# A change to a kernel

A Trainium2 kernel in raw Bass. Each change is traced through the code before it is run; then its result is given, and at the end why.

## The inputs

From the reference program:

~~~python
kernel_name = 'mk_recurrent_d1_jaxref_r8_5989d0'
_drawn_inputs = setup_inputs
def setup_inputs(seed: int=0):
    np.random.seed(seed)
    _w = jnp.asarray
    def _L0_attn_setup():
        import jax, jax.numpy as jnp
        import numpy as np
        import math
        B, S, DM = (1, 256, 512)
        H, HKV, HD = (32, 8, 128)
        EPS = 1e-06
        NEG_INF = -1e+30
        def _alibi_slopes(n_heads: int) -> np.ndarray:
            start = 2 ** (-2 ** (-(math.log2(n_heads) - 3)))
            return np.array([start * start ** i for i in range(n_heads)], dtype=np.float32)
        def _rmsnorm(t, w):
            tf = t.astype(jnp.float32)
            inv = jax.lax.rsqrt(jnp.mean(tf * tf, axis=-1, keepdims=True) + EPS)
            return (tf * inv * w).astype(t.dtype)
        key = jax.random.key(seed)
        ks = jax.random.split(key, 5)
        std = 0.02
        return {'x': jax.random.normal(ks[0], (B, S, DM), dtype=jnp.float32), 'Wq': jax.random.normal(ks[1], (H * HD, DM), dtype=jnp.float32) * std, 'Wk': jax.random.normal(ks[2], (HKV * HD, DM), dtype=jnp.float32) * std, 'Wv': jax.random.normal(ks[3], (HKV * HD, DM), dtype=jnp.float32) * std, 'Wo': jax.random.normal(ks[4], (H * HD, DM), dtype=jnp.float32).T * (std / math.sqrt(2 * 32)), 'q_norm_w': jnp.ones((HD,), dtype=jnp.float32), 'k_norm_w': jnp.ones((HD,), dtype=jnp.float32)}
    _L0_attn_in = _L0_attn_setup()
    def _L0_ffn_setup():
        import jax, jax.numpy as jnp
        import numpy as np
        ALPHA = 32
        R = 16
        SCALING = ALPHA / R
        key = jax.random.key(seed)
        k1, k2, k3, k4 = jax.random.split(key, 4)
        B_, S, D = (4, 256, 512)
        H, r, O = (8, R, 512)
        x = jax.random.normal(k1, (B_, S, D), dtype=jnp.float32)
        A = jax.random.normal(k2, (H, r, D), dtype=jnp.float32) * 0.02
        Bm = jax.random.normal(k3, (H, O, r), dtype=jnp.float32) * 0.02
        Wr = jax.random.normal(k4, (H, D), dtype=jnp.float32) * 0.02
        br = jnp.zeros((H,), dtype=jnp.float32)
        return {'x': x, 'A': A, 'B': Bm, 'Wr': Wr, 'br': br}
    _L0_ffn_in = _L0_ffn_setup()
    _d = {'L0_attn_x': _L0_attn_in['x'], 'L0_attn_Wq': _L0_attn_in['Wq'], 'L0_attn_Wk': _L0_attn_in['Wk'], 'L0_attn_Wv': _L0_attn_in['Wv'], 'L0_attn_Wo': _L0_attn_in['Wo'], 'L0_attn_q_norm_w': _L0_attn_in['q_norm_w'], 'L0_attn_k_norm_w': _L0_attn_in['k_norm_w'], 'L0_ffn_A': _L0_ffn_in['A'], 'L0_ffn_B': _L0_ffn_in['B'], 'L0_ffn_Wr': _L0_ffn_in['Wr'], 'L0_ffn_br': _L0_ffn_in['br']}
    _x0 = _d['L0_attn_x']
    _d['L0_attn_x'] = jax.random.normal(jax.random.fold_in(jax.random.key(seed), 1), (2, 512, 512), dtype=_x0.dtype)
    del _x0
    return _d
def setup_inputs(seed=0):
    import zlib
    import numpy as np
    out = dict(_drawn_inputs(seed))
    spreads = {'L0_attn_q_norm_w': (1.0, 0.6), 'L0_attn_k_norm_w': (1.0, 0.6), 'L0_ffn_br': (0.0, 0.8)}
    factors = {'L0_attn_Wq': 8.0,
     'L0_attn_Wk': 8.0,
     'L0_attn_Wv': 8.0,
     'L0_attn_Wo': 8.0,
     'L0_ffn_A': 8.0,
     'L0_ffn_B': 8.0,
     'L0_ffn_Wr': 8.0}
    for name, (base, spread) in spreads.items():
        noise = np.random.default_rng([zlib.crc32(name.encode()), seed]).standard_normal(out[name].shape)
        drawn = base * np.exp(spread * noise) if base else spread * noise
        out[name] = jnp.asarray(drawn.astype(out[name].dtype))
    for name, factor in factors.items():
        out[name] = (out[name] * factor).astype(out[name].dtype)
    return out
~~~

## The kernel

This version passes the check below. Parts that the changes do not touch are left out, as marked.

~~~python
from contextlib import ExitStack
import numpy as np
import concourse.bass as bass
from concourse import mybir
F32 = mybir.dt.float32
F32R = mybir.dt.float32r
ALU = mybir.AluOpType
ACT = mybir.ActivationFunctionType
AX = mybir.AxisListType
P = 128
BATCH, SEQ, DM = 2, 512, 512
HEADS, GROUPS, HD = 32, 8, 128
HPG = HEADS // GROUPS
QB = SEQ // P
BLOCKS = BATCH * QB
UNITS = GROUPS * BLOCKS
KC = DM // P
QW = HPG * HD
NORMED = HPG + 1
QK = NORMED * HD
QKV = QK + HD
# ... lines 22 to 29 left out
BY_PE = BLOCKS - 2
SILU_SLOT = 4
# ... lines 32 to 38 stand in the diff
C_FACTOR = C_SLOPE + HEADS
C_END = C_FACTOR + GROUPS * NORMED
def constants():
# ... lines 42 to 45 left out
    c[:, C_IDENT:C_DIST] = np.eye(P)
    d = np.arange(P)[:, None] + (SEQ - P) - np.arange(SEQ)[None, :]
    c[:, C_DIST:C_SLOPE] = np.where(d < 0, MASKED, d)
    c[:, C_SLOPE:C_FACTOR] = slopes
    f = np.full((GROUPS, NORMED), math.sqrt(HD))
    f[:, :HPG] = -1.0 / slopes.astype(np.float64).reshape(GROUPS, HPG)
    c[:, C_FACTOR:] = f.reshape(1, -1)
    return c
def counter(per_unit):
    n = len(per_unit)
    def value(g, t, e):
        return g * sum(per_unit) + (t // n) * sum(per_unit) + sum(per_unit[:t % n]) + e
    return value
ONE = counter([1] * BLOCKS)
TWO = counter([2] * BLOCKS)
# ... lines 61 to 68 stand in the diff
def keys_of(t):
    return t % QB + 1
def build(nc, x, wqkv, wo, aw, bt, br, qkw, consts, y):
    with ExitStack() as ctx:
        def sb(name, shape, dt=F32):
            return ctx.enter_context(nc.sbuf_tensor(name, [P, *shape], dt))
        def psum(name, shape):
            return ctx.enter_context(nc.psum_tensor(name, [P, *shape], F32))
        def sem(name):
            return ctx.enter_context(nc.semaphore(name))
        cst = sb("cst", [C_END])
        ident = cst[:, C_IDENT:C_DIST]
        qkw_sb = sb("qkw_sb", [2])
        br_sb = sb("br_sb", [EXPERTS])
        x_sb = sb("x_sb", [BLOCKS, DM])
        xt_hi, xt_lo = (sb(f"xt_{p}", [KC, BLOCKS * P], F32R) for p in ("hi", "lo"))
        w_raw = sb("w_raw", [KC, QKV])
        w_hi, w_lo = (sb(f"w_{p}", [KC, QKV], F32R) for p in ("hi", "lo"))
# ... lines 87 to 89 left out
        qk_norm = sb("qk_norm", [NORMED, HD])
# ... lines 91 to 93 left out
        k_hi, k_lo = (sb(f"k_{p}", [BATCH, SEQ], F32R) for p in ("hi", "lo"))
        v_hi, v_lo = (sb(f"v_{p}", [BATCH, QB, HD], F32R) for p in ("hi", "lo"))
        probs = sb("probs", [HPG, SEQ])
        squared = sb("squared", [QUADS, 2, QB * HPG // 2 * QUAD])
        turning = nc.dram_tensor("turning", (2, QUADS, P, SEQ), F32, kind="Internal").ap()
        moved = [x_sb[:, n * QB:(n + 1) * QB, :].rearrange("p q (s n) -> p q s n", s=2) for n in range(2)]
        pt_hi, pt_lo = (sb(f"pt_{p}", [QB, HPG * P], F32R) for p in ("hi", "lo"))
        bt_hi, bt_lo = pt_hi[:, QB - 1, :], pt_lo[:, QB - 1, :]
# ... lines 102 to 122 left out
        low = probs[:, 0:2, 2 * P:4 * P].rearrange("p a (s l) -> p a s l", s=2)
# ... lines 124 to 126 left out
        lt_hi = pt_hi[:, 2, :].rearrange("p (a s n) -> p a s n", a=2, s=2)
        lt_lo = pt_lo[:, 2, :].rearrange("p (a s n) -> p a s n", a=2, s=2)
        bt_raw = gate[:, BLOCKS - 1, :]
        late_probs = squared[:, :, :, :].rearrange("p k s n -> p k (s n)")
# ... lines 131 to 144 stand in the diff
        low_ps = [b[:, :].rearrange("p (s n) -> p s n", s=2) for b in ffn_ps]
        lt_ps = [score_ps[:, b, 0:2 * P].rearrange("p (s n) -> p s n", s=2) for b in (0, 0, 0, 1)]
# ... lines 147 to 151 left out
        w_first = [sem(f"w_first{c}") for c in range(KC)]
# ... lines 153 to 165 left out
        xt_lo_done = sem("xt_lo_done")
# ... lines 167 to 176 left out
        lt_lo_done = sem("lt_lo_done")
# ... lines 178 to 187 left out
        qkv_ready = sem("qkv_ready")
        squares_ready = sem("squares_ready")
# ... lines 190 to 194 left out
        v_lo_ready = sem("v_lo_ready")
        qk_turned = sem("qk_turned")
        qk_hi_ready = sem("qk_hi_ready")
        k_full_ready = sem("k_full_ready")
        qk_lo_ready = sem("qk_lo_ready")
        scores_ready = sem("scores_ready")
        scores_taken = sem("scores_taken")
        biased_ready = sem("biased_ready")
# ... lines 203 to 209 left out
        pt_hi_ready = sem("pt_hi_ready")
        pt_lo_by_pool = sem("pt_lo_by_pool")
        pt_lo_by_dve = sem("pt_lo_by_dve")
# ... lines 213 to 216 left out
        acc_ready = sem("acc_ready")
# ... lines 218 to 223 left out
        def pipeline(eng, slot):
            with eng.Fori(0, GROUPS - 1) as g:
                for t in range(3, BLOCKS + 3):
                    slot(g, t, GROUPS)
            for t in range(3, BY_PE):
                slot(GROUPS - 1, t, 1)
        def here(t, left):
            return 0 <= t < BLOCKS * left
# ... lines 232 to 238 stand in the diff
            return moved[t % 2][:, :, :, j * P // 2:(j + 1) * P // 2]
        def by_quad(part, j):
            return part[:, j, :].rearrange("p (a s n) -> p a s n", a=QUADS, s=2)
# ... lines 242 to 248 left out
        def _(sp):
            def load_x(t):
                sp.dma_start(x_sb[:, t, :], x[t * P:(t + 1) * P, :]).then_inc(x_loaded[t], 16)
            def load_w(c):
                sp.dma_start(w_raw[:, c, :], wqkv[0:1, :, c * QKV:(c + 1) * QKV].rearrange("a p n -> p (a n)")).then_inc(w_first[c], 16)
            load_x(0)
            load_w(0)
            sp.dma_start(ident, consts[:, C_IDENT:C_DIST]).then_inc(ident_loaded, 16)
            load_x(1)
            for c in range(1, KC):
                load_w(c)
            load_x(2)
            sp.dma_start(aw_raw, aw.rearrange("p (c n) -> p c n", c=KC)).then_inc(ffn_loaded, 16)
            sp.dma_start(cst[:, C_DIST:C_END], consts[:, C_DIST:C_END]).then_inc(small_loaded, 16)
# ... lines 263 to 270 left out
            def move_probs(g, t):
                i, to = t % QB, moved[t % 2]
# ... lines 273 to 282 left out
            def next_w(g, chunks):
                sp.wait_ge(w_lo_done, g * KC + KC)
                for c in chunks:
                    sp.dma_start(w_raw[:, c, :], wqkv[bass.ds(g + 1, 1), :, c * QKV:(c + 1) * QKV].rearrange("a p n -> p (a n)")).then_inc(w_loaded, 16)
# ... lines 287 to 290 left out
            def slot(g, t, left):
                if here(t, left):
# ... lines 293 to 297 left out
                if left == 1 and t == 3:
                    sp.wait_ge(w_lo_done, GROUPS * KC)
                    sp.dma_start(w_raw[:, :, :].rearrange("p c n -> p (c n)").rearrange("p (t n) -> p t n", n=DM),
                                 x[0:(BLOCKS - 2) * P, :].rearrange("(t p) n -> p t n", p=P)).then_inc(x_again, 16)
                    sp.wait_ge(wo_lo_done, GROUPS * HPG)
# ... lines 303 to 317 left out
        def _(pool):
            nc.gpsimd.memset(minus_half[:, :], -0.5).then_inc(half_set, 1)
            nc.gpsimd.memset(squares[:, :, HD:HD + 1], HD * RMS_EPS).then_inc(eps_set, 1)
            nc.gpsimd.memset(acc[:, :, :], 0.0).then_inc(acc_ready, 1)
# ... lines 322 to 325 left out
            def split_w(group, chunks=range(KC)):
                for c in chunks:
                    pool.wait_ge(w_hi_done, group * KC + (c + 1))
                    nc.gpsimd.tensor_tensor(w_lo[:, c, :], w_raw[:, c, :], w_hi[:, c, :].bitcast(F32),
                                            ALU.subtract).then_inc(w_lo_done, 1)
            def split_wo(group, heads):
                for h in heads:
                    pool.wait_ge(wo_hi_done, group * HPG + (h + 1))
                    nc.gpsimd.tensor_tensor(wo_lo[:, h, :], wo_raw[:, h, :], wo_hi[:, h, :].bitcast(F32),
                                            ALU.subtract).then_inc(wo_lo_done, 1)
            def inverse_rms(g, u):
                pool.wait_ge(sums_ready, ONE(g, u, 1))
                nc.gpsimd.tensor_tensor(inv_rms[:, :], sums[:, :], minus_half[:, 0:NORMED],
                                        ALU.pow).then_inc(inv_rms_ready, 1)
                pool.wait_ge(inv_rms_ready, ONE(g, u, 1))
                pool.wait_ge(factor_set, g + (u // BLOCKS + 1))
# ... lines 342 to 351 stand in the diff
                pool.wait_ge(gated_ready, m + 1)
                nc.gpsimd.tensor_tensor(acc[:, m, :], acc[:, m, :], x_late[m], ALU.add).then_inc(y_ready, 1)
# ... lines 354 to 358 left out
            def slot(g, t, left):
                w_due = t % BLOCKS in (5, 6) and here(t - t % BLOCKS + BLOCKS, left)
                if here(t + 1, left):
                    inverse_rms(g, t + 1)
                if w_due and t % BLOCKS == 6:
                    split_w(g + 1, range(EARLY_W, KC))
                if t % BLOCKS == 2 and here(t, left) and t > 2:
                    split_wo(g + t // BLOCKS, range(0, HPG))
                if here(t - 1, left):
# ... lines 368 to 370 left out
            def end(g):
                inverse_rms(g, BLOCKS - 1)
                turned_lo(g, BY_PE - 1)
# ... lines 374 to 394 left out
            slot(0, 2, GROUPS)
            pipeline(pool, slot)
            end(GROUPS - 1)
        @block.scalar
        def _(act):
            def split_w(group, chunks):
                if 0 in chunks:
                    act.wait_ge(w_loaded, group * 16 * KC)
# ... lines 403 to 412 left out
                for h in heads:
                    nc.scalar.activation(wo_hi[:, h, :], wo_raw[:, h, :], ACT.Copy).then_inc(wo_hi_done, 1)
# ... lines 415 to 421 stand in the diff
                for b in range(2):
                    nc.scalar.activation(route[:, b, :], logits[:, b, :], ACT.Exp, bias=logit_max[:, b:b + 1], scale=-1.0,
# ... lines 424 to 432 left out
            def exponentials(g, t, heads):
                n = keys_of(t) * P
                for h in heads:
                    act.wait_ge(biased_ready, PER_HEAD(g, t, h + 1))
                    nc.scalar.activation(probs[:, h, 0:n], probs[:, h, 0:n], ACT.Exp, bias=neg_max[:, h:h + 1],
                                         scale=-1.0, accum_out=total[:, h:h + 1]).then_inc(exp_ready, 1)
            def normalize_probs(g, t, heads, to=probs):
                n = keys_of(t) * P
                act.wait_ge(recip_ready, TWO(g, t, heads[0] // 2 + 1))
                for h in heads:
                    nc.scalar.activation(to[:, h, 0:n], probs[:, h, 0:n], ACT.Copy,
                                         scale=recip[:, h:h + 1]).then_inc(probs_ready, 1)
            def mixed_hi(g, u, left):
                act.wait_ge(mix_ready, ONE(g, u, 1))
# ... lines 447 to 453 stand in the diff
                if ui == 0:
                    nc.scalar.activation(k_full[:, :], k_ps, ACT.Copy, scale=qkw_sb[:, 1:2]).then_inc(k_full_ready, 1)
                nc.scalar.activation(k_hi[:, b, ui * P:(ui + 1) * P], k_ps, ACT.Copy, scale=qkw_sb[:, 1:2]).then_inc(qk_hi_ready, 1)
            def square_qk(g, u):
                act.wait_ge(qkv_ready, ONE(g, u, 1))
                nc.scalar.activation(squares[:, :, 0:HD], qkv_flat[:, 0:QK].rearrange("p (h d) -> p h d", h=NORMED),
                                     ACT.Square).then_inc(squares_ready, 1)
            def value_hi(g, u):
                nc.scalar.activation(v_hi[:, u // QB % BATCH, u % QB, :], v_ps, ACT.Copy).then_inc(v_hi_ready, 1)
            def moved_hi(g, t):
                act.wait_ge(probs_moved, MOVED(g, t, 32))
                if t > 0:
                    act.wait_ge(mix_ready, ONE(g, t, 0))
                for j in range(t % QB + 1):
                    nc.scalar.activation(by_quad(pt_hi, j), moved_block(t, j), ACT.Copy).then_inc(pt_hi_ready, 1)
            def turned_hi(t, n):
                act.wait_ge(probs_turned, last_turns(t) + n + 1)
                if n == 0:
                    act.wait_ge(mix_ready, ONE(GROUPS - 1, t, 0))
                nc.scalar.activation(pt_hi[:, n, :], turn_bank(n), ACT.Copy).then_inc(pt_hi_ready, 1)
            def slot(g, t, left):
                w_due = t % BLOCKS in (5, 6) and here(t - t % BLOCKS + BLOCKS, left)
                wo_due = t % BLOCKS == 2 and here(t, left) and t > 2
                if here(t + 1, left):
                    square_qk(g, t + 1)
# ... lines 479 to 492 stand in the diff
                if here(t, left):
                    normalize_probs(g, t, range(2, HPG))
                if w_due and t % BLOCKS == 6:
# ... lines 496 to 505 stand in the diff
                    gates()
            def end(g):
# ... lines 508 to 510 left out
                exponentials(g, before, range(0, 2))
                moved_hi(g, before - 1)
                for pair in range(2):
                    act.wait_ge(probs_written[pair], WRITTEN(g, before, 0))
                normalize_probs(g, before, range(0, 2), late_probs)
                exponentials(g, before, range(2, HPG))
                act.wait_ge(out_ready, ONE(g, before - 3, 1))
                mixed_hi(g, before - 2, 1)
                turned_qk_hi(g, last)
                normalize_probs(g, before, range(2, HPG), late_probs)
                exponentials(g, last, range(0, 2))
                mixed_hi(g, before - 1, 1)
                normalize_probs(g, last, range(0, 2))
                for n in range(keys_of(before)):
                    turned_hi(before, n)
                exponentials(g, last, range(2, HPG))
                normalize_probs(g, last, range(2, HPG))
                mixed_hi(g, before, 1)
                for n in range(keys_of(last)):
# ... lines 530 to 533 left out
            split_first_w(range(1, KC))
# ... lines 535 to 549 left out
            turned_qk_hi(0, 0)
# ... lines 551 to 553 left out
            exponentials(0, 0, range(0, 2))
            keep_gate_in(0)
            exponentials(0, 0, range(2, HPG))
            normalize_probs(0, 0, range(0, 2))
            turned_qk_hi(0, 1)
# ... lines 559 to 569 left out
            exponentials(0, 1, range(0, 2))
            route_exp(3)
            exponentials(0, 1, range(2, HPG))
            normalize_probs(0, 1, range(0, 2))
            turned_qk_hi(0, 2)
# ... lines 575 to 582 left out
            moved_hi(0, 0)
            slot(0, 2, GROUPS)
            pipeline(act, slot)
            end(GROUPS - 1)
        @block.vector
        def _(dve):
            nc.vector.memset(aw_hi[:, 0, :].bitcast(F32), 0.0).then_inc(aw_zeroed, 1)
            nc.vector.memset(aw_hi[:, 1:KC, :].bitcast(F32), 0.0).then_inc(aw_zeroed, 1)
            nc.vector.memset(aw_lo.bitcast(F32), 0.0).then_inc(aw_zeroed, 1)
            def moments_of(t):
                dve.wait_ge(x_loaded[t], 16)
                nc.vector.bn_stats(bn[:, t, :], x_sb[:, t, :]).then_inc(bn_done, 1)
# ... lines 595 to 598 left out
            def normalize_x(t):
                dve.wait_ge(rstd_done, t + 1)
                nc.vector.tensor_scalar(x_sb[:, t, :], x_sb[:, t, :], moments[:, t, 0:1], rstd[:, t:t + 1],
                                        ALU.subtract, ALU.mult).then_inc(xn_done, 1)
            def split_first_w(c):
                dve.wait_ge(w_hi_done, c + 1)
                dve.wait_ge(w_lo_done, c)
                nc.vector.tensor_tensor(w_lo[:, c, :], w_raw[:, c, :], w_hi[:, c, :].bitcast(F32),
                                        ALU.subtract).then_inc(w_lo_done, 1)
# ... lines 608 to 614 stand in the diff
                for b in range(2):
                    nc.vector.tensor_tensor_reduce(logits[:, b, :], low_ps[p % 2][:, b, LOW:LOW + EXPERTS], br_sb[:, :],
# ... lines 617 to 627 left out
            def turned_low_lo(p):
                dve.wait_ge(lt_hi_done, p + 1)
                nc.vector.tensor_tensor(lt_lo[:, p % 2, :, :], lt_ps[p], lt_hi[:, p % 2, :, :].bitcast(F32),
                                        ALU.subtract).then_inc(lt_lo_done, 1)
            def set_slope(g, t):
                if t > 0:
                    dve.wait_ge(biased_ready, PER_HEAD(g, t, 0))
                col = (g + t // BLOCKS) * HPG
                nc.vector.tensor_copy(slope[:, :], cst[:, bass.ds(col + C_SLOPE, HPG)]).then_inc(slope_set, 1)
                dve.wait_ge(slope_set, g + (t // BLOCKS + 1))
            def set_factor(g, u):
                if u > 0:
                    dve.wait_ge(inv_ready, ONE(g, u, 0))
                col = (g + u // BLOCKS) * NORMED
                nc.vector.tensor_copy(factor[:, :], cst[:, bass.ds(col + C_FACTOR, NORMED)]).then_inc(factor_set, 1)
            def bias(g, t, h, at_end=False):
                n = keys_of(t) * P
                dve.wait_ge(scores_ready, PER_HEAD(g, t, h + 1))
                if t > 0 and h % 2 == 0 and not at_end:
# ... lines 647 to 653 stand in the diff
                nc.vector.reciprocal(recip[:, h:h + 2], total[:, h:h + 2]).then_inc(recip_ready, 1)
            def square_probs(g, t, h):
                n = keys_of(t) * P
                dve.wait_ge(probs_ready, PER_HEAD(g, t, h + 2))
# ... lines 658 to 671 stand in the diff
                                                   op0=ALU.mult, op1=ALU.subtract).then_inc(qk_lo_ready, 1)
                dve.wait_ge(qk_hi_ready, TWO(g, u, 2))
                nc.vector.scalar_tensor_tensor(out=k_lo[:, b, ks], in0=k_ps, scalar=qkw_sb[:, 1:2], in1=k_hi[:, b, ks].bitcast(F32),
                                               op0=ALU.mult, op1=ALU.subtract).then_inc(qk_lo_ready, 1)
            def mixed_lo(g, u, left):
                dve.wait_ge(o_hi_ready, ONE(g, u, 1))
                nc.vector.tensor_tensor(o_part(o_lo, u, left), mixed(u, left), o_part(o_hi, u, left).bitcast(F32),
                                        ALU.subtract).then_inc(o_lo_ready, 1)
            def square_sums(g, u):
                dve.wait_ge(squares_ready, ONE(g, u, 1))
                if u == 0:
                    dve.wait_ge(eps_set, 1)
                nc.vector.tensor_reduce(sums[:, :], squares[:, :, :], AX.X, ALU.add).then_inc(sums_ready, 1)
            def value_lo(g, u):
                b, ui = u // QB % BATCH, u % QB
                dve.wait_ge(v_hi_ready, ONE(g, u, 1))
                nc.vector.tensor_tensor(v_lo[:, b, ui, :], v_ps, v_hi[:, b, ui, :].bitcast(F32), ALU.subtract).then_inc(v_lo_ready, 1)
            def normalize_qk(g, u):
# ... lines 690 to 700 stand in the diff
                                        ALU.subtract).then_inc(pt_lo_by_dve, 1)
            def add_out(g, u):
                m = u % BLOCKS
                dve.wait_ge(out_ready, ONE(g, u, 1))
                nc.vector.tensor_tensor(acc[:, m, :], out_ps[:, :], acc[:, m, :], ALU.add).then_inc(acc_ready, 1)
            def last_y(m, k, share, cols):
                dve.wait_ge(rest_ready, m - (BLOCKS - 2) + 1)
                dve.wait_ge(out_ready, ONE(GROUPS - 1, BLOCKS - 2, k + 1))
                nc.vector.tensor_tensor(acc[:, m, cols], share, gate[:, m, cols], ALU.mult).then_inc(share_gated, 1)
# ... lines 710 to 743 stand in the diff
                bias(g, before, 1)
                square_sums(g, last)
                value_lo(g, last)
                reciprocals(g, before, 0)
                bias(g, before, 2)
                bias(g, before, 3)
                normalize_qk(g, last)
                reciprocals(g, before, 2)
                add_out(g, before - 3)
                mixed_lo(g, before - 2, 1)
                turned_qk_lo(g, last)
                add_out(g, before - 2)
                bias(g, last, 0, at_end=True)
                bias(g, last, 1, at_end=True)
                mixed_lo(g, before - 1, 1)
                reciprocals(g, last, 0)
                turned_lo(before, 0)
                bias(g, last, 2, at_end=True)
                bias(g, last, 3, at_end=True)
                for n in range(1, keys_of(before)):
# ... lines 764 to 767 left out
                for n in range(keys_of(last)):
                    turned_lo(last, n)
                last_y(before, 0, out_ps[:, :], slice(0, DM))
                mixed_lo(g, last, 1)
                for k, cols in enumerate(halves):
                    last_y(last, k + 1, score_ps[:, k, 0:DM // 2], cols)
# ... lines 774 to 783 left out
            nc.vector.tensor_tensor(aw_lo[:, :, 0:LOW + EXPERTS], aw_raw[:, :, :], aw_hi[:, :, 0:LOW + EXPERTS].bitcast(F32),
                                    ALU.subtract).then_inc(ffn_lo_done, 1)
            moments_of(2)
            square_sums(0, 0)
# ... lines 788 to 790 left out
            set_factor(0, 0)
            set_slope(0, 0)
            normalize_qk(0, 0)
# ... lines 794 to 796 left out
            nc.vector.tensor_tensor(bt_lo, bt_raw, bt_hi.bitcast(F32), ALU.subtract).then_inc(ffn_lo_done, 1)
# ... lines 798 to 803 left out
            square_sums(0, 1)
# ... lines 805 to 808 left out
            turned_qk_lo(0, 0)
            normalize_qk(0, 1)
            bias(0, 0, 0)
            bias(0, 0, 1)
# ... lines 813 to 815 left out
            bias(0, 0, 2)
            bias(0, 0, 3)
# ... lines 818 to 821 left out
            turned_qk_lo(0, 1)
# ... lines 823 to 826 left out
            square_probs(0, 0, 0)
            square_sums(0, 2)
            value_lo(0, 2)
            turned_x_lo(6)
            normalize_qk(0, 2)
            turned_x_lo(7)
            router_logits(2)
            square_probs(0, 0, 2)
            bias(0, 1, 0)
            bias(0, 1, 1)
            scale_low(2)
            router_logits(3)
            bias(0, 1, 2)
            bias(0, 1, 3)
            reciprocals(0, 1, 0)
            scale_low(3)
            turned_qk_lo(0, 2)
# ... lines 844 to 846 left out
            square_probs(0, 1, 0)
            square_probs(0, 1, 2)
            dve.wait_ge(acc_ready, 1)
            slot(0, 2, GROUPS)
            pipeline(dve, slot)
            end(GROUPS - 1)
        @block.tensor
        def _(pe):
# ... lines 855 to 858 left out
            def project(g, t, chunks=range(KC)):
                m = t % BLOCKS
                rows = slice(m * P, (m + 1) * P)
                if 0 in chunks:
                    if t > 0:
                        pe.wait_ge(qk_norm_ready, ONE(g, t - 1, 1))
                        pe.wait_ge(v_lo_ready, ONE(g, t - 1, 1))
                    if t < 2:
                        pe.wait_ge(xt_lo_done, t + 1)
                for c in chunks:
                    if m == 0:
                        pe.wait_ge(w_lo_done, (g + t // BLOCKS) * KC + (c + 1))
                    for bank, lo, hi in ((0, 0, QW), (1, QW, QKV)):
                        last = three(qkv_ps[:, bank, 0:hi - lo], xt_hi[:, c, rows], xt_lo[:, c, rows],
                                     w_hi[:, c, lo:hi], w_lo[:, c, lo:hi], c == 0, c == KC - 1)
                    if m == BLOCKS - 1 and c < EARLY_W:
                        last.then_inc(w_left, 1)
                if KC - 1 in chunks:
                    last.then_inc(qkv_ready, 1)
            def turn_x(t):
# ... lines 879 to 892 stand in the diff
                    pe.wait_ge(ffn_lo_done, 1)
                if p >= 2:
                    pe.wait_ge(gate_in_kept, p + 1)
                pe.wait_ge(xt_lo_done, 2 * p + 2)
                for b in range(2):
                    rows = slice((2 * p + b) * P, (2 * p + b + 1) * P)
                    for c in range(KC):
                        last = three(low_ps[p % 2][:, b, :], xt_hi[:, c, rows], xt_lo[:, c, rows],
                                     aw_hi[:, c, :], aw_lo[:, c, :], c == 0, c == KC - 1)
                last.then_inc(low_done, 1)
# ... lines 903 to 911 stand in the diff
            def gate_in(t):
                if t == 0:
                    pe.wait_ge(ffn_lo_done, 2)
                pe.wait_ge(lt_lo_done, t // 2 + 1)
                if t in (2, 3):
                    pe.wait_ge(gate_in_kept, t - 1)
                elif t == 6:
                    pe.wait_ge(gate_in_kept, 6)
                elif t == 7:
# ... lines 921 to 924 left out
            def scores(g, t, h):
                n, hs, b = keys_of(t) * P, slice(h * HD, (h + 1) * HD), t // QB % BATCH
                if h == 0:
# ... lines 928 to 938 stand in the diff
                    last = three(out, q_hi[:, hs], q_lo[:, hs], k_hi[:, b, 0:n], k_lo[:, b, 0:n], True, True)
                last.then_inc(scores_ready, 1)
# ... lines 941 to 954 stand in the diff
                    pe.wait_ge(probs_ready, PER_HEAD(GROUPS - 1, t, HPG))
                if t == BY_PE and n == 1:
                    pe.wait_ge(v_lo_ready, ONE(GROUPS - 1, BLOCKS - 1, 1))
                if t == BY_PE and n == 2:
                    pe.wait_ge(qk_lo_ready, K_AND_Q_LO(GROUPS - 1, BLOCKS, 0))
                for h in range(HPG):
                    tr = pe.transpose(turn_bank(n)[:, h * P:(h + 1) * P], source[:, h, n * P:(n + 1) * P], ident)
                tr.then_inc(probs_turned, 1)
            def mix(g, u, left):
                i, b = u % QB, u // QB % BATCH
                pe.wait_ge(v_lo_ready, ONE(g, u, 1))
                if u > 0:
# ... lines 967 to 977 stand in the diff
                pe.wait_ge(o_lo_ready, ONE(g, u, 1))
                pe.wait_ge(acc_ready, 1 + ONE(g, u - 1, 1))
                for h in range(HPG):
                    if u % BLOCKS == 0:
                        pe.wait_ge(wo_lo_done, (g + u // BLOCKS) * HPG + (h + 1))
                    last = three(out_ps[:, :], o_hi[:, h, :], o_lo[:, h, :], wo_hi[:, h, :], wo_lo[:, h, :], h == 0, h == HPG - 1)
                last.then_inc(out_ready, 1)
            def last_out(g, u):
                pe.wait_ge(o_lo_ready, ONE(g, u, 1))
                pe.wait_ge(biased_ready, PER_HEAD(g, u, HPG))
                for k, cols in enumerate(halves):
                    for h in range(HPG):
                        last = three(score_ps[:, k, 0:DM // 2], o_hi[:, h, :], o_lo[:, h, :],
                                     wo_hi[:, h, cols], wo_lo[:, h, cols], h == 0, h == HPG - 1)
# ... lines 992 to 1004 stand in the diff
                    turn_q(g, t + 1)
                    turn_k(g, t + 1)
                if here(t + 2, left):
                    project(g, t + 2)
            def end(g):
                before, last = BLOCKS - 2, BLOCKS - 1
                scores(g, before, 0)
                scores(g, before, 1)
                mix(g, before - 2, 1)
                scores(g, before, 2)
                scores(g, before, 3)
                out(g, before - 3)
                turn_q(g, last)
                turn_k(g, last)
                out(g, before - 2)
                scores(g, last, 0)
                scores(g, last, 1)
                mix(g, before - 1, 1)
                for n in range(keys_of(before)):
                    turn_probs(before, n)
                scores(g, last, 2)
                scores(g, last, 3)
# ... lines 1027 to 1031 left out
                for n in range(2, keys_of(last)):
# ... lines 1033 to 1037 left out
            for _ in range(WARMING):
                pe.matmul(score_ps[:, 0, 0:AW], zeros[:, 0:P], zeros, start=True, stop=True)
# ... lines 1040 to 1043 left out
            project(0, 0, range(2, KC))
# ... lines 1045 to 1048 left out
            project(0, 1, range(2, KC))
            turn_low(0)
            turn_q(0, 0)
            turn_k(0, 0)
# ... lines 1053 to 1055 left out
            scores(0, 0, 0)
            scores(0, 0, 1)
            gate_in(0)
            scores(0, 0, 2)
            scores(0, 0, 3)
            turn_q(0, 1)
            turn_k(0, 1)
            project(0, 2, range(0, 2))
            turn_low(1)
            project(0, 2, range(2, KC))
# ... lines 1066 to 1071 left out
            scores(0, 1, 0)
            scores(0, 1, 1)
            low_ranks(3)
            turn_q(0, 2)
            turn_k(0, 2)
            scores(0, 1, 2)
            scores(0, 1, 3)
            project(0, 3, range(0, 2))
            turn_low(2)
            project(0, 3, range(2, KC))
# ... lines 1082 to 1087 left out
            slot(0, 2, GROUPS)
            pipeline(pe, slot)
            end(GROUPS - 1)
def kernel(L0_attn_x, L0_attn_Wq, L0_attn_Wk, L0_attn_Wv, L0_attn_Wo, L0_attn_q_norm_w, L0_attn_k_norm_w,
# ... lines 1092 to 1094 left out
    def by_group(w, heads):
        return np.asarray(w).reshape(GROUPS, heads * HD, KC, P).transpose(0, 3, 2, 1)
    wqkv = np.concatenate([by_group(L0_attn_Wq, HPG), by_group(L0_attn_Wk, 1), by_group(L0_attn_Wv, 1)], axis=3)
    wo = np.asarray(L0_attn_Wo).reshape(DM, GROUPS, HPG, HD).transpose(1, 3, 2, 0)
    aw = np.concatenate([np.asarray(L0_ffn_A).reshape(LOW, DM), np.asarray(L0_ffn_Wr)], axis=0)
    aw = aw.reshape(LOW + EXPERTS, KC, P).transpose(2, 1, 0)
# ... lines 1101 to 1117 left out
~~~

## The check

Each version is built for the chip and then run in the instruction-level simulator with its race detector on. The run must end, and the outputs must be finite and agree with the reference within bounds. A version can fail by a data race, a semaphore race, a deadlock, NaN or inf, wrong values, a read of memory that it has not written, or a refusal by the build. The simulator fills memory that was never written with NaN and refuses most reads of bytes that still belong to an earlier tile.

## Change 1, to the kernel above

~~~diff
--- before.py
+++ after.py
@@ -32,7 +32,6 @@
 EARLY_W = 2
 QUAD = 32
 QUADS = P // QUAD
-LO_BY_DVE = (2, 3)
 C_IDENT = 0
 C_DIST = C_IDENT + P
 C_SLOPE = C_DIST + SEQ
@@ -61,8 +60,6 @@
 PER_HEAD = counter([HPG] * BLOCKS)
 PER_KEY_BLOCK = counter([i + 1 for i in range(QB)] * BATCH)
 PER_BATCH = counter(([1] + [0] * (QB - 1)) * BATCH)
-LO_POOL = counter([1, 2, 3, QB - len(LO_BY_DVE)] * BATCH)
-LO_DVE = counter([0, 0, 0, len(LO_BY_DVE)] * BATCH)
 WRITTEN = counter([16 * QUADS] * BLOCKS)
 MOVED = counter([32] * BLOCKS)
 K_AND_Q_LO = counter(([1] + [2] * (QB - 1)) * BATCH)
@@ -131,14 +128,16 @@
         x_late = [w_raw[:, :, :].rearrange("p c n -> p (c n)")[:, m * DM:(m + 1) * DM] for m in range(BLOCKS - 2)]
         x_late += [wo_raw[:, m, :] for m in range(2)]
         qkv_ps = psum("qkv_ps", [2, 512])
-        score_ps = psum("score_ps", [2, 512])
-        turn_ps = psum("turn_ps", [2, 512])
+        score_ps = psum("score_ps", [3, 512])
+        turn_ps = psum("turn_ps", [512])
         mix_ps = psum("mix_ps", [512])
         mixed_by_head = mix_ps[:, :].rearrange("p (h n) -> p h n", h=HPG)
         mixed_by_quad = mix_ps[:, :].rearrange("p (a h n) -> p h a n", a=QUADS, h=HPG)
         out_ps = psum("out_ps", [512])
         qkv_flat = qkv_ps[:, :, :].rearrange("p a n -> p (a n)")
         v_ps = qkv_flat[:, QK:QKV]
+        k_turn_ps = qkv_flat[:, QKV:QKV + P]
+        x_turn_ps = [turn_ps[:, :], score_ps[:, 2, :]]
         halves = [slice(0, DM // 2), slice(DM // 2, DM)]
         ffn_ps = [mix_ps, out_ps]
         gate_ps = [ffn_ps[b] for b in (0, 1, 0, 1, 0, 1, 1, 0)]
@@ -232,7 +231,7 @@
         def by_pe(t, left):
             return left == 1 and t >= BY_PE
         def turn_bank(n):
-            return (qkv_ps[:, 0, :], qkv_ps[:, 1, :], turn_ps[:, 1, :], turn_ps[:, 0, :])[n]
+            return (qkv_ps[:, 0, :], qkv_ps[:, 1, :], turn_ps[:, :], score_ps[:, 2, :])[n]
         def last_turns(t):
             return sum(keys_of(u) for u in range(BY_PE, t))
         def moved_block(t, j):
@@ -342,10 +341,9 @@
                 nc.gpsimd.tensor_tensor(inv[:, :], inv_rms[:, :], factor[:, :], ALU.mult).then_inc(inv_ready, 1)
             def turned_lo(g, t):
                 for j in range(t % QB + 1):
-                    if t % QB < QB - 1 or j not in LO_BY_DVE:
-                        pool.wait_ge(pt_hi_ready, PER_KEY_BLOCK(g, t, j + 1))
-                        nc.gpsimd.tensor_tensor(by_quad(pt_lo, j), moved_block(t, j), by_quad(pt_hi, j).bitcast(F32),
-                                                ALU.subtract).then_inc(pt_lo_by_pool, 1)
+                    pool.wait_ge(pt_hi_ready, PER_KEY_BLOCK(g, t, j + 1))
+                    nc.gpsimd.tensor_tensor(by_quad(pt_lo, j), moved_block(t, j), by_quad(pt_hi, j).bitcast(F32),
+                                            ALU.subtract).then_inc(pt_lo_by_pool, 1)
             def finish_y(m):
                 pool.wait_ge(acc_ready, 1 + ONE(GROUPS - 1, m, 1))
                 nc.gpsimd.tensor_tensor(acc[:, m, :], acc[:, m, :], gate[:, m, :], ALU.mult).then_inc(gated_ready, 1)
@@ -415,7 +413,7 @@
             def turned_x_hi(t):
                 act.wait_ge(xt_turned, t + 1)
                 nc.scalar.activation(xt_hi[:, :, t * P:(t + 1) * P],
-                                     turn_ps[:, t % 2, :].rearrange("p (c n) -> p c n", c=KC),
+                                     x_turn_ps[t % 2].rearrange("p (c n) -> p c n", c=KC),
                                      ACT.Copy).then_inc(xt_hi_done, 1)
             def route_exp(p):
                 act.wait_ge(logits_done, 2 * p + 2)
@@ -447,7 +445,7 @@
                 nc.scalar.activation(o_part(o_hi, u, left), mixed(u, left), ACT.Copy).then_inc(o_hi_ready, 1)
             def turned_qk_hi(g, u):
                 b, ui = u // QB % BATCH, u % QB
-                q_ps, k_ps = turn_ps[:, 0, :], turn_ps[:, 1, 0:P]
+                q_ps, k_ps = turn_ps[:, :], k_turn_ps
                 act.wait_ge(qk_turned, TWO(g, u, 1))
                 nc.scalar.activation(q_hi[:, :] if ui > 0 else q_full[:, :], q_ps, ACT.Copy, scale=qkw_sb[:, 0:1]).then_inc(qk_hi_ready, 1)
                 act.wait_ge(qk_turned, TWO(g, u, 2))
@@ -479,14 +477,12 @@
                     value_hi(g, t + 1)
                 if here(t, left):
                     exponentials(g, t, range(0, 2))
+                if here(t, left):
+                    exponentials(g, t, range(2, HPG))
                 if w_due and t % BLOCKS == 6:
                     split_w(g + 1, range(2, 3))
                 if here(t, left):
                     normalize_probs(g, t, range(0, 2))
-                if here(t - 1, left):
-                    moved_hi(g, t - 1)
-                if here(t, left):
-                    exponentials(g, t, range(2, HPG))
                 if wo_due:
                     act.wait_ge(out_ready, ONE(g, t - 2, 0))
                     split_wo(g + t // BLOCKS, range(0, 2))
@@ -496,10 +492,12 @@
                     split_w(g + 1, range(3, KC))
                 if wo_due:
                     split_wo(g + t // BLOCKS, range(2, HPG))
+                if here(t + 1, left):
+                    turned_qk_hi(g, t + 1)
                 if here(t - 2, left):
                     mixed_hi(g, t - 2, left)
-                if here(t + 1, left):
-                    turned_qk_hi(g, t + 1)
+                if here(t - 1, left):
+                    moved_hi(g, t - 1)
                 if w_due and t % BLOCKS == 5:
                     split_w(g + 1, range(0, EARLY_W))
                 if left == 1 and t == SILU_SLOT:
@@ -608,7 +606,7 @@
             def turned_x_lo(t):
                 dve.wait_ge(xt_hi_done, t + 1)
                 nc.vector.tensor_tensor(xt_lo[:, :, t * P:(t + 1) * P],
-                                        turn_ps[:, t % 2, :].rearrange("p (c n) -> p c n", c=KC),
+                                        x_turn_ps[t % 2].rearrange("p (c n) -> p c n", c=KC),
                                         xt_hi[:, :, t * P:(t + 1) * P].bitcast(F32), ALU.subtract).then_inc(xt_lo_done, 1)
             def router_logits(p):
                 dve.wait_ge(low_done, p + 1)
@@ -647,7 +645,7 @@
                     dve.wait_ge(probs_squared, TWO(g, t - 1, h // 2 + 1))
                 dve.sem_inc(scores_taken, 1)
                 nc.vector.tensor_tensor_reduce(
-                    probs[:, h, 0:n], score_ps[:, h % 2, 0:n], cst[:, C_DIST + SEQ - n:C_DIST + SEQ],
+                    probs[:, h, 0:n], score_ps[:, h % 3, 0:n], cst[:, C_DIST + SEQ - n:C_DIST + SEQ],
                     slope[:, h:h + 1], HUGE, ALU.add, ALU.min, neg_max[:, h:h + 1]).then_inc(biased_ready, 1)
             def reciprocals(g, t, h):
                 dve.wait_ge(exp_ready, PER_HEAD(g, t, h + 2))
@@ -658,14 +656,14 @@
                 if t > 0:
                     dve.wait_ge(probs_written[h // 2], WRITTEN(g, t, 0))
                 if t >= 2 and h == 2:
-                    dve.wait_ge(pt_lo_by_pool, LO_POOL(g, t - 1, 0))
+                    dve.wait_ge(pt_lo_by_pool, PER_KEY_BLOCK(g, t - 1, 0))
                 blocks = squared[:, :, h // 2, :].rearrange("p k (j h n) -> p h j k n", j=QB, h=HPG // 2)
                 nc.vector.transpose(blocks[:, :, 0:keys_of(t), :, :],
                                     probs[:, h:h + 2, 0:n].rearrange("p h (j k n) -> p h j k n", k=QUADS, n=QUAD)).then_inc(probs_squared, 1)
             def turned_qk_lo(g, u):
                 b, ui = u // QB % BATCH, u % QB
                 ks = slice(ui * P, (ui + 1) * P)
-                q_ps, k_ps = turn_ps[:, 0, :], turn_ps[:, 1, 0:P]
+                q_ps, k_ps = turn_ps[:, :], k_turn_ps
                 if ui > 0:
                     dve.wait_ge(qk_hi_ready, TWO(g, u, 1))
                     nc.vector.scalar_tensor_tensor(out=q_lo[:, :], in0=q_ps, scalar=qkw_sb[:, 0:1], in1=q_hi[:, :].bitcast(F32),
@@ -690,11 +688,6 @@
                 dve.wait_ge(inv_ready, ONE(g, u, 1))
                 nc.vector.tensor_tensor(qk_norm[:, :, :], qkv_flat[:, 0:QK].rearrange("p (h d) -> p h d", h=NORMED),
                                         inv[:, :].unsqueeze(2).broadcast_to([P, NORMED, HD]), ALU.mult).then_inc(qk_norm_ready, 1)
-            def moved_lo(g, t):
-                for j in LO_BY_DVE:
-                    dve.wait_ge(pt_hi_ready, PER_KEY_BLOCK(g, t, j + 1))
-                    nc.vector.tensor_tensor(by_quad(pt_lo, j), moved_block(t, j), by_quad(pt_hi, j).bitcast(F32),
-                                            ALU.subtract).then_inc(pt_lo_by_dve, 1)
             def turned_lo(t, n):
                 dve.wait_ge(pt_hi_ready, PER_KEY_BLOCK(GROUPS - 1, t, n + 1))
                 nc.vector.tensor_tensor(pt_lo[:, n, :], turn_bank(n), pt_hi[:, n, :].bitcast(F32),
@@ -710,34 +703,35 @@
                 dve.wait_ge(share_gated, k + 1)
                 nc.vector.tensor_tensor(acc[:, m, cols], acc[:, m, cols], x_late[m][:, cols], ALU.add).then_inc(last_y_ready, 1)
             def slot(g, t, left):
-                if t % BLOCKS == 0 and here(t, left):
-                    set_slope(g, t)
-                if here(t + 1, left):
-                    if (t + 1) % BLOCKS == 0:
-                        set_factor(g, t + 1)
-                    square_sums(g, t + 1)
                 if here(t, left):
                     bias(g, t, 0)
                     bias(g, t, 1)
                 if here(t + 1, left):
+                    square_sums(g, t + 1)
+                if here(t, left):
+                    bias(g, t, 2)
+                    bias(g, t, 3)
+                if (t + 1) % BLOCKS == 0 and here(t + 1, left):
+                    set_slope(g, t + 1)
+                if here(t + 1, left):
                     value_lo(g, t + 1)
-                    normalize_qk(g, t + 1)
                 if here(t, left):
                     reciprocals(g, t, 0)
-                    bias(g, t, 2)
-                    bias(g, t, 3)
+                if here(t + 1, left):
+                    normalize_qk(g, t + 1)
+                if (t + 2) % BLOCKS == 0 and here(t + 2, left):
+                    set_factor(g, t + 2)
+                if here(t, left):
                     reciprocals(g, t, 2)
-                    square_probs(g, t, 0)
                 if here(t - 3, left):
                     add_out(g, t - 3)
                 if here(t, left):
+                    square_probs(g, t, 0)
                     square_probs(g, t, 2)
+                if here(t + 1, left):
+                    turned_qk_lo(g, t + 1)
                 if here(t - 2, left):
                     mixed_lo(g, t - 2, left)
-                if here(t + 1, left):
-                    turned_qk_lo(g, t + 1)
-                if here(t - 1, left) and (t - 1) % QB == QB - 1:
-                    moved_lo(g, t - 1)
             def end(g):
                 before, last = BLOCKS - 2, BLOCKS - 1
                 bias(g, before, 0)
@@ -879,14 +873,14 @@
                 pe.wait_ge(xn_done, t + 1)
                 if t == 4:
                     pe.wait_ge(qk_hi_ready, 1)
-                elif t == 5:
-                    pe.wait_ge(qk_lo_ready, 1)
-                elif t >= 6:
-                    pe.wait_ge(qk_lo_ready, t - 4)
+                elif t == 6:
+                    pe.wait_ge(qk_lo_ready, 2)
+                elif t == 7:
+                    pe.wait_ge(biased_ready, PER_HEAD(0, 0, 3))
                 elif t >= 2:
                     pe.wait_ge(xt_lo_done, t - 1)
                 for c in range(KC):
-                    tr = pe.transpose(turn_ps[:, t % 2, c * P:(c + 1) * P], x_sb[:, t, c * P:(c + 1) * P], ident)
+                    tr = pe.transpose(x_turn_ps[t % 2][:, c * P:(c + 1) * P], x_sb[:, t, c * P:(c + 1) * P], ident)
                 tr.then_inc(xt_turned, 1)
             def low_ranks(p):
                 if p == 0:
@@ -903,9 +897,9 @@
             def turn_low(p):
                 pe.wait_ge(low_scaled, 2 * p + 2)
                 if p == 1:
-                    pe.wait_ge(biased_ready, PER_HEAD(0, 0, 3))
+                    pe.wait_ge(biased_ready, PER_HEAD(0, 0, HPG))
                 elif p >= 2:
-                    pe.wait_ge(biased_ready, PER_HEAD(0, 1, p + 1))
+                    pe.wait_ge(biased_ready, PER_HEAD(0, 1, HPG))
                 for b in range(2):
                     tr = pe.transpose(lt_ps[p][:, b, :], low[:, p % 2, b, :], ident)
                 tr.then_inc(low_turned, 1)
@@ -928,11 +922,15 @@
                     pe.wait_ge(qk_lo_ready, K_AND_Q_LO(g, t + 1, 0))
                     if t % QB == 0:
                         pe.wait_ge(k_full_ready, PER_BATCH(g, t, 1))
-                if t > 0 or h >= 2:
-                    pe.wait_ge(biased_ready, PER_HEAD(g, t, h - 1))
+                if t > 0 and h == 0:
+                    pe.wait_ge(biased_ready, PER_HEAD(g, t, 0))
+                if h == 3:
+                    pe.wait_ge(biased_ready, PER_HEAD(g, t, 1))
                 if t < 2 and h == 0:
                     pe.wait_ge(lt_lo_done, t + 1)
-                out = score_ps[:, h % 2, 0:n]
+                if t < 2 and h == 2:
+                    pe.wait_ge(xt_lo_done, (6, BLOCKS)[t])
+                out = score_ps[:, h % 3, 0:n]
                 if t % QB == 0:
                     last = pe.matmul(out, q_full[:, hs], k_full[:, :], start=True, stop=True)
                 else:
@@ -941,14 +939,14 @@
             def turn_q(g, u):
                 pe.wait_ge(qk_norm_ready, ONE(g, u, 1))
                 if u < 3:
-                    pe.wait_ge(xt_lo_done, (4, 6, BLOCKS)[u])
+                    pe.wait_ge(xt_lo_done, (3, 5, 7)[u])
                 else:
                     pe.wait_ge(qk_lo_ready, K_AND_Q_LO(g, u, 0))
                 for h in range(HPG):
-                    tr = pe.transpose(turn_ps[:, 0, h * P:(h + 1) * P], qk_norm[:, h, :], ident)
+                    tr = pe.transpose(turn_ps[:, h * P:(h + 1) * P], qk_norm[:, h, :], ident)
                 tr.then_inc(qk_turned, 1)
             def turn_k(g, u):
-                pe.transpose(turn_ps[:, 1, 0:P], qk_norm[:, HPG, :], ident).then_inc(qk_turned, 1)
+                pe.transpose(k_turn_ps, qk_norm[:, HPG, :], ident).then_inc(qk_turned, 1)
             def turn_probs(t, n):
                 source = probs if t == BLOCKS - 1 else late_probs
                 if n == 0:
@@ -967,11 +965,9 @@
                     pe.wait_ge(o_lo_ready, ONE(g, u - 1, 1))
                 for j in range(i + 1):
                     if by_pe(u, left):
-                        pe.wait_ge(pt_lo_by_dve, LO_DVE(g, BY_PE, 0) + last_turns(u) + j + 1)
-                    elif i == QB - 1 and j in LO_BY_DVE:
-                        pe.wait_ge(pt_lo_by_dve, LO_DVE(g, u, j - LO_BY_DVE[0] + 1))
+                        pe.wait_ge(pt_lo_by_dve, last_turns(u) + j + 1)
                     else:
-                        pe.wait_ge(pt_lo_by_pool, LO_POOL(g, u, j + 1))
+                        pe.wait_ge(pt_lo_by_pool, PER_KEY_BLOCK(g, u, j + 1))
                     last = three(mix_ps[:, :], v_hi[:, b, j, :], v_lo[:, b, j, :], pt_hi[:, j, :], pt_lo[:, j, :], j == 0, j == i)
                 last.then_inc(mix_ready, 1)
             def out(g, u):
@@ -992,13 +988,10 @@
                     last.then_inc(out_ready, 1)
             def slot(g, t, left):
                 if here(t, left):
-                    scores(g, t, 0)
-                    scores(g, t, 1)
+                    for h in range(HPG):
+                        scores(g, t, h)
                 if here(t - 3, left):
                     out(g, t - 3)
-                if here(t, left):
-                    scores(g, t, 2)
-                    scores(g, t, 3)
                 if here(t - 2, left):
                     mix(g, t - 2, left)
                 if here(t + 1, left):
~~~

### Trace

1. The hunks in order.
   - `LO_BY_DVE`, `LO_POOL` and `LO_DVE` go; `PER_KEY_BLOCK` replaces them.
   - PSUM: `score_ps` becomes 3 banks and `turn_ps` 1. New names are `k_turn_ps`, inside `qkv_flat`, and `x_turn_ps`.
   - `turn_bank` 2 and 3 become `turn_ps` and `score_ps` bank 2.
   - Pool `turned_lo` does all key blocks.
   - ACT: `turned_x_hi` and `turned_qk_hi` take the new sources, and the slot is reordered.
   - DVE: `turned_x_lo` and `turned_qk_lo` take the new sources, `bias` reads `h % 3`, `moved_lo` goes, the slot is reordered, and slope and factor are set one slot earlier.
   - PE: new waits in `turn_x`, `turn_low`, `scores` and `turn_q`; new targets in `turn_x`, `turn_q`, `turn_k` and `scores`; new counts in `mix`; four scores run together.

2. Space. PSUM was 2+2+2+1+1 = 8 banks and is now 2+3+1+1+1 = 8. It fits.

3. Key-block counts. `PER_KEY_BLOCK` is [1,2,3,4] per batch, the former Pool plus DVE counts. Pool now increments once per block, so `mix` for u=3 waits up to 6+4 = 10 and Pool reaches 10. With `moved_lo` gone, only the tail's `turned_lo` raises `pt_lo_by_dve`, so `last_turns(u) + j + 1` starts at 1. The counts agree.

4. Score banks. Heads 0,1,2,3 use banks 0,1,2,0. Does head 3 overwrite head 0 unread? `if h == 3: pe.wait_ge(biased_ready, PER_HEAD(g, t, 1))` waits for head 0's bias. At t>0, head 0 waits for every previous bias, which also covers banks 1 and 2. Closed.

5. Start-up use of `score_ps` bank 2 and `turn_ps`. `turn_x(4)` waits for `qk_hi_ready` 1, the q_full copy, and unit 0 has no q_lo read. `turn_x(6)` waits for `qk_lo_ready` 2, which is k_lo of unit 0 plus q_lo of unit 1. `turn_x(7)` waits for bias 3 of unit 0, head 2's read of bank 2. `scores(0,0,2)` waits for `xt_lo_done` 6, `scores(0,1,2)` for 8. `turn_q` waits for 3, 5 and 7, covering tiles 2, 4 and 6 in `turn_ps`. `project(0,2)` needs tile 2 and `project(0,3)` tile 3; the preceding waits of 3 and 5 cover them. `turn_low` in bank 0 now waits for head 3, which returned there. These close.

6. Slot order, middle trip t=4, for a deadlock. PE runs scores(4), out(1), mix(2), turn(5), project(6). mix(2) needs pt_lo(2) from `moved_hi(2)`, which ACT ran in slot 3, and o_lo(1) from DVE slot 3. ACT's `turned_qk_hi(5)` needs turn(5), which needs `normalize_qk(5)`; DVE runs that after `reciprocals(4,0)`, whose exponentials ACT has already issued. `moved_hi(3)` waits for mix(2), which PE issues before turn(5). No cycle appears in the printed lines; SP's `move_probs` waits are left out.

7. Slope and factor. At t=7 `set_slope(g, 8)` follows all four biases of unit 7 and waits on their count. At t=6 `set_factor(g, 8)` waits for `inv_ready` through unit 7. With left=1 the slots stop at t=5 and neither fires. Closed.

8. New place of the turned k. QK = 640 and QKV = 768, so `k_turn_ps` is flat columns 768 to 895. That is bank 1 of `qkv_ps`, columns 256 to 383. `project` writes bank 1 columns 0 to 255 through `((0, 0, QW), (1, QW, QKV))`. The bytes are disjoint but the bank and the partitions are the same. Formerly k lay in `turn_ps` bank 1.

9. Does anything keep `project` off that bank while k is read? In `slot`, PE issues `turn_q(g, t + 1)`, `turn_k(g, t + 1)`, then `project(g, t + 2)`. For t=4, `project(g,6)` waits only for `qk_norm_ready` ONE(5,1) and `v_lo_ready` ONE(5,1). `turn_q(5)` has already waited for the former. The latter comes from `value_lo(5)`, which DVE issues before `normalize_qk(5)`. The weight wait applies only at m == 0. So PE goes on at once: chunk 0 into bank 0, then bank 1, and both banks for chunks 1 to 3.

10. Meanwhile ACT runs the q copy from `turn_ps`, waits for `qk_turned` TWO(5,2), and reads `k_ps` from bank 1 into `k_hi`. DVE then reads `k_ps` again for `k_lo` after `qk_hi_ready`. The first PE wait on these reads is `qk_lo_ready` in `scores(g, t + 1, 0)`, in the next slot and after the projection. Nothing orders PE's bank 1 writes with either read. The Trainium skill's PSUM page says disjoint columns do not help: a TensorE write and a ScalarE or VectorE access to one bank and quadrant raise PSUM_COLLISION, and the readers mostly get wrong data.

11. The start has it too: `turn_k(0,0)` follows `project(0,1)`, whose `qkv_ready` lets `square_qk(0,1)` read bank 1 on ACT while the k transpose is written there; lines around it are left out. `project(0,2, range(0, 2))` directly follows `turn_k(0,1)` in print, with unit 1's k reads unordered against it. Would values fail instead? `start` clears bits, not data, and bank 1's accumulation has finished before `turn_k` overwrites the bits. By bytes alone the values stay right.

12. Tail. `turn_bank(1)` covers the k columns. `scores(g, last, 0)` waits for all `qk_lo_ready` before any `turn_probs`, so that reuse is ordered. `turn_bank(3)`, in `score_ps` bank 2, is used only for the last unit, after its probabilities.

13. Weighing. Counts, byte reuse and slot order hold as printed. The one fault is same-bank traffic on `qkv_ps` bank 1, recurring in nearly every unit from the first ones. The forecast is a PSUM bank conflict, reported as a race. The doubt is whether the detector flags disjoint columns of one bank.

Verdict before the run: it fails with a data race (chance of passing: 24 in 100).

### Result

The version failed with a data race.

~~~text
PsumBankConflict: PSUM bank conflict (core 0): Activation READ(qkv_ps) and the earlier PE WRITE(qkv_ps) both use PSUM bank 1, partitions 0-31, and nothing orders them: the earlier instruction is PE instruction #116 and engine Activation is only synchronized with PE instructions through #109.
Prior Instruction I-2509 :  PE Matmult out=[dt.float32@qkv_ps_set+768:[[1024, 128], [1, 128]]] in=[dt.float32@cst_set:[[712, 128], [1, 128]], dt.float32@qk_norm_set+512:[[640, 128], [1, 128]]] start_tensor_calc=True stop_tensor_calc=True is_transpose=True tile_size=(128, 128) tile_position=(0, 0)  update:S[qk_turned]++1
Current Instruction I-727 : ACT Activation wait:S[qkv_ready]>=2 out=[dt.float32@squares_set:[[645, 128], [129, 5], [1, 128]]] in=[dt.float32@qkv_ps_set:[[1024, 128], [1, 640]], 0, 1, 0] func=ActivationFunctionType.Square  update:S[squares_ready]++1
~~~

## Trying a fix

Steps 8 to 11 found it: PE instruction #116, the transpose to `qkv_ps_set+768`, meets Activation's Square, ordered only through #109, in bank 1. Turned k needs another bank; `score_ps` bank 1 is idle between `bias` and the next scores. `turn_k` must await its bias, and `lt_ps[3]` must leave.

~~~diff
--- before.py
+++ after.py
@@ -137,5 +137,5 @@
         qkv_flat = qkv_ps[:, :, :].rearrange("p a n -> p (a n)")
         v_ps = qkv_flat[:, QK:QKV]
-        k_turn_ps = qkv_flat[:, QKV:QKV + P]
+        k_turn_ps = score_ps[:, 1, 0:P]
         x_turn_ps = [turn_ps[:, :], score_ps[:, 2, :]]
         halves = [slice(0, DM // 2), slice(DM // 2, DM)]
@@ -143,5 +143,5 @@
         gate_ps = [ffn_ps[b] for b in (0, 1, 0, 1, 0, 1, 1, 0)]
         low_ps = [b[:, :].rearrange("p (s n) -> p s n", s=2) for b in ffn_ps]
-        lt_ps = [score_ps[:, b, 0:2 * P].rearrange("p (s n) -> p s n", s=2) for b in (0, 0, 0, 1)]
+        lt_ps = [score_ps[:, b, 0:2 * P].rearrange("p (s n) -> p s n", s=2) for b in (0, 0, 0, 2)]
         x_loaded = [sem(f"x_loaded{t}") for t in range(BLOCKS)]
         ident_loaded = sem("ident_loaded")
@@ -947,4 +947,6 @@
                 tr.then_inc(qk_turned, 1)
             def turn_k(g, u):
+                if u > 0:
+                    pe.wait_ge(biased_ready, PER_HEAD(g, u - 1, 2))
                 pe.transpose(k_turn_ps, qk_norm[:, HPG, :], ident).then_inc(qk_turned, 1)
             def turn_probs(t, n):
~~~

`scores(g, u, 0)` already waits for `k_lo` of unit u, so bank 1 is read before it is rewritten; the new wait covers head 1's bias on the other side. `lt_ps[3]` follows all biases of unit 1, which frees bank 2. No bank is added. The printed orders show no deadlock at `turn_k(0, 1)` or `turn_k(0, 2)`. The doubt is start-up and SP lines left out, where the first fault may have hidden another. A pass is more likely than not. Chance of passing: 69 in 100.

The patched version passed the check.

The pass confirms the move in the simulator; the version was not run on a chip. It cures the fault. The wait adds order only at `turn_k(0, 2)`: it, and the PE work behind it, give up overlap with head 1's bias. At `turn_k(0, 1)` the order is there already, by inference, since `scores(0, 0, 2)` waits for `xt_lo_done` 6. That count comes from `turned_x_lo(5)`, in left-out DVE lines: before the change `turn_x(5)` waited for `qk_lo_ready` 1, which puts it after `turned_qk_lo(0, 0)`, and it must precede `bias(0, 0, 2)`, so the only gap is the one after `bias(0, 0, 1)`. In the slots and the tail, `turn_q` waits for a `normalize_qk` that DVE issues after that bias. "`lt_ps[3]` must leave" is too strong: `turn_low(3)` could await unit 2's `k_lo`. "Turned k needs another bank" is too strong as well, since the rule asks only that the accesses be ordered; no run tried that. No run tested that hunk alone.

## Why change 1 failed

PSUM accesses by different engines must be ordered by bank and quadrant, not by bytes. The check enforces this, and the Trainium skill's PSUM page gives it for the chip: a TensorE write beside a ScalarE read collides even at disjoint columns, and the reader mostly gets wrong data. Before the change k went to `turn_ps[:, 1, 0:P]`, a bank that no projection result uses.

The trace in hindsight. The forecast was right. Step 8 found the shared bank and step 11 named the reported pair; steps 9 and 10 developed another first, the next projection against the reads of k. The run stopped earlier, so that pair was never reported; the patched version lacks it, since k shares no bank with a projection. The result settles step 13's doubt: disjoint columns of one bank are flagged. Step 6 left SP's waits open; the patched version ran to its end with the same slot order, so they close no cycle there.

To carry over. When a PSUM result moves into spare columns of another tensor's bank, list every engine's accesses to the same quadrants of that bank, at any column and neighbouring units' reads included. For each one that is on a different engine from the new write or from one of its reads, find the wait or chain of waits that orders the two.
